# A change to a kernel

A Trainium2 kernel in raw Bass. Each change is traced through the code before it is run; then its result is given, and at the end why.

## The inputs

From the reference program:

~~~python
kernel_name = 'mk_gps_d1_gnn_r8_7c1fde'
~~~

The reference program's inputs, by name, type and shape:

~~~text
x: float32 [2500, 512]
src: int32 [40000]
dst: int32 [40000]
edge_type_10: int32 [40000]
edge_weight: float32 [40000]
L0_gnn_Wq: float32 [2, 512, 512]
L0_gnn_bq: float32 [2, 512]
L0_gnn_Wk: float32 [2, 512, 512]
L0_gnn_bk: float32 [2, 512]
L0_gnn_Wv: float32 [2, 512, 512]
L0_gnn_bv: float32 [2, 512]
L0_gnn_Ws: float32 [2, 512, 512]
L0_gnn_bs: float32 [2, 512]
L0_gnn_W1: float32 [512, 1024]
L0_gnn_b1: float32 [1024]
L0_gnn_W2: float32 [1024, 512]
L0_gnn_b2: float32 [512]
L0_gnn_ln_g: float32 [512]
L0_gnn_ln_b: float32 [512]
L0_mix_W_in: float32 [512, 512]
L0_mix_b_in: float32 [512]
L0_mix_Wq: float32 [64, 32]
L0_mix_Wk: float32 [64, 32]
L0_mix_Wv: float32 [64, 64]
L0_mix_W_out: float32 [512, 512]
L0_mix_b_out: float32 [512]
L0_ffn_w_gate: float32 [1408, 512]
L0_ffn_w_up: float32 [1408, 512]
L0_ffn_w_down: float32 [512, 1408]
~~~

## The kernel

This version passes the check below. Parts that the changes do not touch are left out, as marked.

~~~python
from contextlib import ExitStack
import concourse.bass as bass
from concourse import mybir
P = 128
N = 2500
C = 512
KC = C // P
H = 8
D = C // H
E = 40000
LAYERS = 2
NT = -(-N // P)
NP = NT * P
LAST = N - (NT - 1) * P
ET = -(-E // P)
EK = -(-ET // P)
# ... lines 17 to 19 left out
RUN = G * P
# ... lines 21 to 25 left out
NODES = GN * P
# ... lines 27 to 34 left out
AW = C + H
# ... lines 36 to 42 left out
class Memory:
# ... lines 44 to 50 left out
    def sb(self, name, shape, dt=F32):
        return self.stack.enter_context(self.nc.sbuf_tensor(f"{self.prefix}_{name}", shape, dt))
    def ps(self, name, shape, dt=F32):
        return self.stack.enter_context(self.nc.psum_tensor(f"{self.prefix}_{name}", shape, dt))
    def sem(self, name):
        self.sems.append(self.nc.alloc_semaphore(f"{self.prefix}_{name}"))
        return self.sems[-1]
class Chain:
    def __init__(self, engine, sem, base=0):
        self.engine, self.sem, self.base, self.n = engine, sem, base, 0
# ... lines 61 to 67 left out
def product(pe, out, left, right, start, stop):
    for n, (i, j) in enumerate(((0, 1), (1, 0), (0, 0))):
        last = pe.matmul(out, left[i], right[j], start=start and n == 0, stop=stop and n == 2)
    return last
# ... lines 72 to 82 left out
def make_constants(nc, mem, T):
    T["ident"] = mem.sb("ident", [P, P])
# ... lines 85 to 91 left out
    ident, identb, lane, laneb = T["ident"], T["identb"], T["lane"], T["laneb"]
# ... lines 93 to 132 left out
    T["last"] = mem.sb("last", [P, RUN], BF16)
    T["linked"] = mem.sb("linked", [H, 2 * CH, 2 * CH], BF16)
def order_edges(nc, a, T, ordered):
    with ExitStack() as stack:
        m = Memory(nc, stack, "disorder")
        R, W = 125, E // 125
        here = m.sb("here", [R, W], I32)
        after = m.sb("after", [R, W], I32)
# ... lines 141 to 144 left out
        landed, filled, steps, counted, summed = (m.sem(s) for s in ("landed", "filled", "steps", "counted", "summed"))
# ... lines 146 to 182 left out
        before = m.sb("before", [P, P])
# ... lines 184 to 259 left out
def index_edges(nc, a, T, ordered):
    with ExitStack() as stack:
        m = Memory(nc, stack, "index")
        raw = m.sb("raw", [P, 2, EK, P], I32)
# ... lines 264 to 305 left out
        localised, flat, kept_rows, rows_out = (m.sem(x) for x in ("localised", "flat", "kept_rows", "rows_out"))
        blocks = [(b, min(P, SLOTS - b * P)) for b in range(-(-SLOTS // P))]
        landed, filled, built, step_done, counted, summed, picked, placed, spread_done, turned, ends_done, ends_sum \
            = (m.sem(x) for x in ("landed", "filled", "built", "steps", "counted", "summed", "picked", "placed",
# ... lines 310 to 314 left out
        with nc.Block() as block:
            @block.gpsimd
            def _(pool):
                pool.memset(raw[:, 0, :, :], -1).then_inc(filled, 1)
                pool.memset(raw[:, 1, :, :], 0).then_inc(filled, 1)
# ... lines 320 to 325 left out
            def _(sp):
# ... lines 327 to 343 left out
                for b, n in blocks:
                    sp.dma_start(T["local_rows"][b * P:b * P + n, :], local_rows[0:n, b, :]).then_inc(rows_out, 16)
                sp.wait_ge(rows_out, 16 * len(blocks))
            @block.vector
            def _(vec):
# ... lines 349 to 361 left out
                vec.wait_ge(summed, 1)
# ... lines 363 to 387 left out
                ident = T["ident"][0:NT, 0:NT]
# ... lines 389 to 462 left out
            def _(pe):
# ... lines 464 to 469 left out
                pe.matmul(psb[:], ones[:], low[:], start=True, stop=True).then_inc(summed, 1)
# ... lines 471 to 482 left out
                for n, (g, k) in enumerate(flip_groups):
                    if n >= 2:
                        pe.wait_ge(copied, n - 1)
                    for j in range(k):
                        last = pe.transpose(pst[n % 2][:, j * P:(j + 1) * P], spread[:, (g + j) * P:(g + j + 1) * P],
                                            T["ident"][:])
                    last.then_inc(turned, 1)
# ... lines 490 to 512 stand in the diff
        x_in = [m.sem(f"x_in{b}") for b in range(XB)]
        xn_out = [m.sem(f"xn_out{b}") for b in range(XB)]
        padded, normed = m.sem("padded"), m.sem("normed")
        kv_out = [m.sem(f"kv_out{b}") for b in range(2)]
# ... lines 517 to 523 stand in the diff
        rest = m.sb("rest", [P, KC, P], F32R)
# ... lines 525 to 527 left out
        psW = [m.ps(f"psW{i}", [P, KC, P]) for i in range(2)]
# ... lines 529 to 541 left out
        with nc.Block() as block:
            @block.sync
            def _(sp):
# ... lines 545 to 550 left out
                def store(i):
                    sp.wait_ge(normed, i + 1)
                    sp.dma_start(xn_dram[i * P:(i + 1) * P, :], x[:, i % XB, :]).then_inc(xn_out[i % XB], 16)
                for i in range(XB):
                    load(i)
                for j, n in enumerate(names):
# ... lines 557 to 562 left out
                    sp.dma_start(bias[:, j], a[f"L0_gnn_b{n}"][layer, :].partition_broadcast(P)).then_inc(bias_in, 16)
# ... lines 564 to 570 left out
                def store_unit(u):
# ... lines 572 to 577 left out
                    else:
                        sp.dma_start(ternary["rows"][2][at, 0:C].rearrange("p (c e) -> p c e", e=P), mag[:, u % RAW].bitcast(F32)
                                     ).then_inc(unit_out[u % RAW], 16)
                        sp.wait_ge(rests, f + 1)
                        sp.dma_start(ternary["rows"][2][at, C:2 * C].rearrange("p (c e) -> p c e", e=P), rest[:].bitcast(F32)
                                     ).then_inc(rest_out, 16)
                sp.wait_ge(w_lows, 4 * KC)
# ... lines 585 to 591 stand in the diff
                    if i + XB < NT:
                        sp.wait_ge(turned, i + 1)
                        sp.wait_ge(biased, i + 1)
# ... lines 595 to 602 left out
                    sp.wait_ge(unit_out[b], 16 * len(range(b, UNITS, RAW)))
# ... lines 604 to 609 stand in the diff
            def _(pe):
                def flip(i):
                    pe.wait_ge(normed, i + 1)
                    for k in range(KC):
                        last = pe.transpose(psT[i % 2][:, k * P:(k + 1) * P], x[:, i % XB, k * P:(k + 1) * P], T["ident"][:])
                    last.then_inc(turned, 1)
                def flip_unit(u):
# ... lines 617 to 621 left out
                    for c in range(KC):
                        last = pe.transpose(psW[u % 2][:, c, :], quant[:, u % RAW, c, :], T["ident"][:])
                    last.then_inc(unit_turned, 1)
                flip(0)
                for i in range(NT):
# ... lines 627 to 639 stand in the diff
                        if j == 1:
                            for u in units(i - 1):
                                flip_unit(u)
            @block.scalar
# ... lines 644 to 650 stand in the diff
                        act.wait_ge(unit_out[u % RAW], u // RAW * 16)
# ... lines 652 to 669 left out
                def take(u):
                    act.wait_ge(unit_turned, u + 1)
                    act.copy(mag[:, u % RAW], psW[u % 2][:]).then_inc(taken, 1)
                ln.root(act, 0)
# ... lines 674 to 688 stand in the diff
                    if i:
# ... lines 690 to 696 left out
                    if i:
# ... lines 698 to 709 stand in the diff
                    act.wait_ge(kv_out[b], 32 * (NT // 2))
            @block.vector
            def _(vec):
                def normalise(i):
# ... lines 714 to 717 left out
                    ln.scale(vec, i)
# ... lines 719 to 726 stand in the diff
                    vec.wait_ge(sized, (u + 1) * KC)
# ... lines 728 to 746 left out
                normalise(0)
# ... lines 748 to 774 stand in the diff
                    if i:
                        q_less(i - 1, 0)
                    if i + 2 < NT:
# ... lines 778 to 784 stand in the diff
                    add(i, V_)
# ... lines 786 to 789 left out
                    add(i, Q_)
# ... lines 791 to 793 left out
            def _(pool):
                ln.set_eps(pool)
                pool.wait_ge(bias_in, 16 * 4)
                for i in range(NT):
# ... lines 798 to 800 left out
                    pool.tensor_tensor(enc[:, i % 2, :], x[:, i % XB, :], bias[:, S_, :], ALU.add).then_inc(biased, 1)
                    if i == NT - 1 - XB:
                        pool.wait_ge(turned, i + 1)
# ... lines 804 to 827 stand in the diff
        x_in = [m.sem(f"x_in{b}") for b in range(XB)]
        enc_in = [m.sem(f"enc_in{b}") for b in range(2)]
        combined, steps = m.sem("combined"), m.sem("steps")
        kv_out = [m.sem(f"kv_out{b}") for b in range(2)]
# ... lines 832 to 838 stand in the diff
                def load(i):
                    sp.dma_start(agg[:, i % XB, :], agg_dram[i * P:(i + 1) * P, :]).then_inc(x_in[i % XB], 16)
                    sp.dma_start(x[:, i % XB, :], base_dram[i * P:(i + 1) * P, :]).then_inc(x_in[i % XB], 16)
                def load_enc(i):
                    sp.dma_start(enc[:, i % 2, :], enc_dram[i * P:(i + 1) * P, :]).then_inc(enc_in[i % 2], 16)
                for i in range(XB):
                    load(i)
                for j, n in enumerate(names):
                    for k in range(KC):
# ... lines 848 to 850 left out
                        sp.dma_start(raw[:, i % RAW, :], a[f"L0_gnn_W{n}"][layer, k * P:(k + 1) * P, :]
                                     ).then_inc(w_in[i % RAW], 16)
                    sp.dma_start(bias[:, j], a[f"L0_gnn_b{n}"][layer, :].partition_broadcast(P)).then_inc(bias_in, 16)
# ... lines 854 to 860 stand in the diff
                        load(i + XB)
                    if i + 2 < NT:
                        sp.wait_ge(base_out[i % 2], i // 2 * 16 + 16)
# ... lines 864 to 869 stand in the diff
                    pe.wait_ge(combined, i + 1)
                    for k in range(KC):
                        last = pe.transpose(psT[i % 2][:, k * P:(k + 1) * P], x[:, i % XB, k * P:(k + 1) * P], T["ident"][:])
                    last.then_inc(turned, 1)
                flip(0)
                for i in range(NT):
# ... lines 876 to 888 stand in the diff
            @block.scalar
# ... lines 890 to 907 stand in the diff
            def _(vec):
                def combine_tile(i):
# ... lines 910 to 914 left out
                    c.then(vec.tensor_scalar(den[:], agg[:, i % XB, C:AW], 1e-16, None, ALU.add))
# ... lines 916 to 920 left out
                    vec.tensor_tensor(x[:, i % XB, :], x[:, i % XB, :], agg[:, i % XB, 0:C], ALU.add
# ... lines 922 to 935 stand in the diff
                vec.wait_ge(bias_in, 16 * 4)
                for i in range(NT):
                    b = i % 2
                    if i + 1 < NT:
# ... lines 940 to 958 stand in the diff
                        c.then(vec.tensor_tensor(q, q, part[k], ALU.subtract))
# ... lines 960 to 962 left out
            def _(pool):
                pool.wait_ge(bias_in, 16 * 4)
                for i in range(NT):
                    pool.wait_ge(enc_in[i % 2], i // 2 * 16 + 16)
                    pool.tensor_tensor(enc[:, i % 2, :], enc[:, i % 2, :], bias[:, S_, :], ALU.add).then_inc(biased, 1)
def node_tiles(nc, engine, T, slot, n):
    return nc.values_load_multi_w_load_instructions(T["tile_of"][0:1, bass.ds(slot, n)], engines=[engine.engine],
# ... lines 970 to 976 stand in the diff
        AB = 4
# ... lines 978 to 990 stand in the diff
        rows_at = [y_space[:, cut + k * row_bytes:cut + (k + 1) * row_bytes].bitcast(BF16) for k in range(2)]
        cut += 2 * row_bytes
        hotT = [y_space[:, cut + k * B * P // 2:cut + (k + 1) * B * P // 2].bitcast(BF16) for k in range(2)]
        cut += B * P
        agg = y_space[:, 0:AB * AW].rearrange("p (t w) -> p t w", w=AW)
        pair = y_space[0:H, 0:4 * CH * CH].rearrange("p (a b) -> p a b", a=2 * CH)
        near, rows, run, top = (q_space[:, k * RUN:(k + 1) * RUN] for k in range(4))
        near = near.rearrange("p (g e) -> p g e", e=P)
        wv = q_space[:, 4 * RUN:4 * RUN + R * AW].rearrange("p (r w) -> p r w", w=AW)
        psQ = [m.ps(f"psQ{i}", [P, C]) for i in range(B)]
        psA = m.ps("psA", [P, 2, 2, C])
# ... lines 1002 to 1009 left out
# ... lines 1010 to 1015 stand in the diff
# ... lines 1016 to 1018 left out
        halves = ((0, C // 2), (C // 2, AW))
        by_g = scores[:].rearrange("p (c g h) -> p g c h", c=CH, g=G)
        weights = scores[:].rearrange("p (s h) -> p s h", h=H)
        with nc.Block() as block:
            @block.sync
            def _(sp):
# ... lines 1025 to 1030 stand in the diff
                    if k >= 2:
                        sp.wait_ge(hotT_ready, (k - 1) * (PER_ROWS // B))
# ... lines 1033 to 1041 stand in the diff
                    arrive(ET + t, v_arrived)
# ... lines 1043 to 1062 left out
            def _(vec):
                vec.memset(zeros[:], 0.0).then_inc(blank, 1)
                vec.memset(scores[:, USED * H:], 0.0).then_inc(padded, 1)
# ... lines 1066 to 1075 left out
                for j in range(BATCHES):
# ... lines 1077 to 1080 left out
                    for i in range(B):
# ... lines 1082 to 1084 left out
                        vec.tensor_tensor(prod[:, s % (2 * B), :], psQ[i][:], one(ring[:, bass.ds(arrival % NB, 1), :]),
# ... lines 1086 to 1091 stand in the diff
                                      prod[:, at:at + V, :].rearrange("p i (h d) -> p i h d", h=H), AX.X,
# ... lines 1093 to 1127 left out
                for n, (g, k) in enumerate(parts):
                    s = slice(g * P, (g + k) * P)
                    vec.tensor_tensor(rows[:, s], rows[:, s], top[:, s], ALU.subtract).then_inc(ready, 1)
# ... lines 1131 to 1137 left out
                for s in range(USED):
# ... lines 1139 to 1144 left out
                    if s >= R:
                        vec.wait_ge(summed, s - R + 2)
                    vec.tensor_scalar(hot[:, s % R, :], lane, local[:, s:s + 1], None, ALU.is_equal).then_inc(hots, 1)
                    if s % B == 0:
                        if s >= R:
                            vec.wait_ge(summed, s + B + 1 - R)
# ... lines 1151 to 1162 left out
            def _(act):
# ... lines 1164 to 1177 left out
                for n, (g, k) in enumerate(parts):
                    act.wait_ge(ready, n + 1)
                    act.activation(rows[:, g * P:(g + k) * P], rows[:, g * P:(g + k) * P], ACT.Exp,
                                   scale=float(D) ** -0.5).then_inc(exped, 1)
                act.wait_ge(blank, 1)
                act.sem_inc(evicted, 2)
                for d in range(NT):
                    full = act.value_load(T["full_at"][0:1, d:d + 1], min_val=1, max_val=SLOTS + 1)
                    act.wait_ge(summed, full if d < NT - 1 else USED + 1)
                    if d >= AB:
                        act.wait_ge(agg_out[d % AB], d // AB * 16)
                    for e, (lo, hi) in enumerate(halves):
                        act.copy(agg[:, d % AB, lo:hi], psA[:, d % 2, e, 0:hi - lo]).then_inc(kept, 1)
                    act.wait_ge(kept, 2 * d + 2)
                    act.copy(psA[:, d % 2, :, 0:C // 2 + H], zeros[:]).then_inc(evicted, 1)
                    act.dma_start(agg_dram[d * P:(d + 1) * P, :], agg[:, d % AB, :]).then_inc(agg_out[d % AB], 16)
                for b in range(AB):
# ... lines 1195 to 1206 stand in the diff
                    for i in range(B):
                        if j:
                            pe.wait_ge(multiplied, j * B + i - B + 1)
                        for k in range(3):
# ... lines 1211 to 1216 stand in the diff
                    if n >= 2:
                        pe.wait_ge(in_rows, n - 1)
                    for j in range(k):
                        last = pe.transpose(pst[n % 2][:, j, :], near[:, g + j, :], T["ident"][:])
# ... lines 1221 to 1226 left out
                for n, (g, k) in enumerate(parts):
# ... lines 1228 to 1231 left out
                        pe.wait_ge(stored, n - 1)
# ... lines 1233 to 1238 stand in the diff
                    d = tiles[s % B]
                    pe.wait_ge(hots, s + 1)
                    pe.wait_ge(beside, s // B + 1)
                    pe.wait_ge(weighted, s + 1)
# ... lines 1243 to 1249 stand in the diff
    def __init__(self, nc, m, n, prefix="ln"):
# ... lines 1251 to 1261 left out
    def stats(self, vec, row, turn=0):
# ... lines 1263 to 1268 left out
    def root(self, act, turn=0):
# ... lines 1270 to 1272 left out
        act.activation(self.std[:], self.mv[:, :, 1], ACT.Sqrt, bias=self.eps[:, 0:1]).then_inc(self.have_std, 1)
    def scale(self, vec, turn=0):
# ... lines 1275 to 1280 left out
def turn_group(pe, T, tile, psT, turned, free, wait_free):
# ... lines 1282 to 1285 left out
            last = pe.transpose(psT[n % 2][:, k, :], tile[:, n, k * P:(k + 1) * P], T["ident"][:])
        last.then_inc(turned, 1)
def node_mlp(nc, a, T, y_dram, enc_dram, qT, folded, x3_dram, y3_dram):
    with ExitStack() as stack:
        m = Memory(nc, stack, "mlp")
        FC = F1 // P
        RAW = 4
        raw = m.sb("raw", [P, RAW, C])
# ... lines 1294 to 1298 left out
        enc = m.sb("enc", [P, GN, C])
# ... lines 1300 to 1306 left out
        psT = [m.ps(f"psT{i}", [P, KC, P]) for i in range(2)]
# ... lines 1308 to 1311 left out
        b_in, w_highs, w_lows, x_in, x_biased, mixed, enc_mixed, x3_out, y3_out, enc_used = (
            m.sem(s) for s in ("b_in", "w_highs", "w_lows", "x_in", "x_biased", "mixed", "enc_mixed", "x3_out", "y3_out",
# ... lines 1314 to 1329 left out
        with nc.Block() as block:
            @block.sync
            def _(sp):
# ... lines 1333 to 1335 left out
                for i, (rows, _part) in enumerate(pieces):
# ... lines 1337 to 1341 left out
                    sp.dma_start(raw[:, i % RAW, :], rows).then_inc(w_in[i % RAW], 16)
                sp.dma_start(yres[:], rows_of(y_dram, 0)).then_inc(yres_in, 16)
                sp.dma_start(enc[:], rows_of(enc_dram, 0)).then_inc(enc_in, 16)
# ... lines 1345 to 1352 left out
                def group(g, end):
# ... lines 1354 to 1356 left out
                    if later(g):
                        sp.wait_ge(enc_used, g)
                        sp.dma_start(enc[:], rows_of(enc_dram, g)).then_inc(enc_in, 16)
# ... lines 1360 to 1430 left out
            def _(act):
                def high(g, n):
                    act.wait_ge(turned, g * GN + n + 1)
                    act.copy(yT[:, 0, :, n * P:(n + 1) * P], psT[n % 2][:]).then_inc(yT_high, 1)
                def stage_q(g):
                    act.copy(q[:], qT[:, :, bass.ds(g * NODES, NODES)]).then_inc(q_in, 1)
# ... lines 1437 to 1546 left out
def combine_and_project_slices(nc, a, T, xn_dram, agg_dram, base_dram, y_dram, qT, folded):
    with ExitStack() as stack:
# ... lines 1549 to 1551 left out
        raw = m.sb("raw", [P, KC, C])
# ... lines 1553 to 1557 left out
        xT = m.sb("xT", [P, 2, KC, NODES], F32R)
# ... lines 1559 to 1570 left out
        psT = [m.ps(f"psT{i}", [P, KC, P]) for i in range(2)]
# ... lines 1572 to 1592 left out
        with nc.Block() as block:
# ... lines 1594 to 1725 left out
            def _(act):
# ... lines 1727 to 1744 left out
                def group(g, end):
# ... lines 1746 to 1758 left out
                    for n in range(GN):
                        act.wait_ge(s["projected"], g * GN + n + 1)
                        ps = psQ[n % 2]
# ... lines 1762 to 1859 left out
                    vec.tensor_scalar(kdiag[:, e, :], T["ident"][:], ktop[:, e:e + 1], None, ALU.mult
                                      ).then_inc(s["ktopped"], 1)
# ... lines 1862 to 1882 left out
def gated_ffn(nc, a, T, ternary, x3_dram, y3_dram, out):
    with ExitStack() as stack:
        m = Memory(nc, stack, "ffn")
        W = {"gateT": m.sb("gateT", [P, KC, FFN], F32R), "upT": m.sb("upT", [P, KC, FFN], F32R),
# ... lines 1887 to 1896 left out
        psT = [m.ps(f"psT{i}", [P, KC, P]) for i in range(2)]
        psP = [m.ps(f"psP{i}", [P, NODES]) for i in range(KC)]
# ... lines 1899 to 1909 left out
        with nc.Block() as block:
# ... lines 1911 to 1938 left out
            def _(pe):
# ... lines 1940 to 1949 left out
                def group(g, end):
                    pe.wait_ge(yT_in, g * GN + GN)
                    for f in range(FK):
                        if not later(g):
                            pe.wait_ge(up_in[f], 32)
                        for j, w in enumerate((W["gateT"], W["upT"])):
                            s = (g * FK + f) * 2 + j
                            for k in range(KC):
                                if later(g) or f or j:
                                    pe.wait_ge(scaled if k < 2 else added, 2 * s - 1 + k % 2)
# ... lines 1960 to 1986 left out
            def _(act):
                def high(g, n):
                    act.wait_ge(turned, g * GN + n + 1)
                    act.copy(yT[:, 0, :, n * P:(n + 1) * P], psT[n % 2][:]).then_inc(yT_high, 1)
# ... lines 1991 to 1999 left out
                def smooth(g, f):
                    act.wait_ge(summed, (g * FK + f) * 2 + 1)
                    act.activation(silu[:, f % 2, :], sums[:, f % 2, 0, 0, :], ACT.Silu).then_inc(silued, 1)
                def round_h(g, f):
                    act.wait_ge(multiplied, g * FK + f + 1)
                    act.copy(hT[:, 0, f, :], h[:, f % 2, :]).then_inc(hT_high, 1)
# ... lines 2006 to 2020 left out
            def _(pool):
                def total(g, f, j):
                    pool.wait_ge(added, ((g * FK + f) * 2 + j) * 2 + 2)
                    pool.tensor_tensor(sums[:, f % 2, j, 0, :], sums[:, f % 2, j, 0, :], sums[:, f % 2, j, 1, :],
                                       ALU.add).then_inc(summed, 1)
# ... lines 2026 to 2036 left out
            def _(vec):
# ... lines 2038 to 2043 left out
                def add(g, f, j):
                    s = (g * FK + f) * 2 + j
                    for k in range(2, KC):
                        half = sums[:, f % 2, j, k - 2, :]
                        vec.wait_ge(partial, s * KC + k + 1)
                        vec.wait_ge(scaled, s * 2 + k - 1)
                        vec.scalar_tensor_tensor(out=half, in0=psP[k][:],
                                                 scalar=W["means"][:, j, f * KC + k:f * KC + k + 1],
                                                 in1=half, op0=ALU.mult, op1=ALU.add).then_inc(added, 1)
                def multiply(g, f):
                    vec.wait_ge(silued, g * FK + f + 1)
                    vec.wait_ge(summed, (g * FK + f) * 2 + 2)
# ... lines 2056 to 2086 left out
def gps_layer(nc, a, out):
    with ExitStack() as whole:
        kept = Memory(nc, whole, "kept")
        T = {}
# ... lines 2091 to 2096 stand in the diff
        make_constants(nc, kept, T)
        with ExitStack() as edges:
            share_edges(nc, Memory(nc, edges, "edges"), T)
            ordered = [nc.dram_tensor(n, (ET * P, 1), I32).ap() for n in ("ordered_dst", "ordered_src")]
            order_edges(nc, a, T, ordered)
            index_edges(nc, a, T, ordered)
            for layer in range(LAYERS):
# ... lines 2104 to 2117 stand in the diff
            folded = m.sb("folded", [P, 2, C])
            combine_and_project_slices(nc, a, T, xn, agg_rows, base, y1, qT, folded)
            node_mlp(nc, a, T, y1, xn, qT, folded, x3, y3)
        gated_ffn(nc, a, T, ternary, x3, y3, out)
# ... lines 2122 to 2136 left out
~~~

## The check

Each version is built for the chip and then run in the instruction-level simulator with its race detector on. The run must end, and the outputs must be finite and agree with the reference within bounds. A version can fail by a data race, a semaphore race, a deadlock, NaN or inf, wrong values, a read of memory that it has not written, or a refusal by the build. The simulator fills memory that was never written with NaN and refuses most reads of bytes that still belong to an earlier tile. The race detector takes semaphore waits and drains, with what follows from them, as order. Queue order serves between TensorE's matmuls and transposes, except in the row-tile case below; on another engine it does not order a compute instruction's write after an earlier compute instruction's read, whatever the distance. It also counts as data races, when nothing orders them, two engines on one PSUM bank and 32-partition quadrant, reads included; two matmuls from different row tiles of one tiling mode into one bank and quadrant; and two Pool instructions in which different Q7 cores both read or both write the same 16 partitions, the cores being counted from each operand's start partition. A wait on an engine's compute instruction covers its earlier compute instructions. Most reads of SBUF or PSUM bytes last written under another tensor's name are refused, padding included.

## Change 1, to the kernel above

~~~diff
--- before.py
+++ after.py
@@ -490,23 +490,23 @@
                 pe.wait_ge(ends_done, 1)
                 pe.matmul(pse[:], T["head_of"][:], ends[:].rearrange("p e c -> p (e c)"), start=True,
                           stop=True).then_inc(ends_sum, 1)
-def normalise_project(nc, a, T, xn_dram, k_dram, v_dram, base_dram, ternary):
+def normalise_project(nc, a, T, xn_dram, k_dram, v_dram, base_dram, xT_dram, ternary):
     with ExitStack() as stack:
         layer, XB = 0, 3
         m = Memory(nc, stack, f"proj{layer}")
-        names = ("s", "k", "v", "q")
+        names = ("k", "v", "q", "s")
         RAW = 4
-        S_, K_, V_, Q_ = range(4)
+        K_, V_, Q_, S_ = range(4)
         raw = m.sb("raw", [P, RAW, C])
-        w = m.sb("w", [P, 2, 4 * KC, C], F32R)
+        w = m.sb("w", [P, 2, 3 * KC, C], F32R)
         bias = m.sb("bias", [P, 4, C])
         x = m.sb("x", [P, XB, C])
         ln = LayerNorm(nc, m, 1)
         enc = m.sb("enc", [P, 2, C])
-        xT = m.sb("xT", [P, 2, 2, KC, P], F32R)
+        xT = m.sb("xT", [P, 2, KC, 2, P], F32R)
         out = m.sb("out", [P, 2, 3, C])
         psT = [m.ps(f"psT{i}", [P, KC * P]) for i in range(2)]
-        psP = [m.ps(f"psP{i}", [P, C]) for i in range(4)]
+        psP = [m.ps(f"psP{i}", [P, C]) for i in range(3)]
         w_in = [m.sem(f"w_in{i}") for i in range(RAW)]
         bias_in = m.sem("bias_in")
         w_highs, w_lows, xT_high = (m.sem(s) for s in ("w_highs", "w_lows", "xT_high"))
@@ -517,7 +517,10 @@
         base_out = [m.sem(f"base_out{b}") for b in range(2)]
         turned, xT_ready, projected, ready, split, rounded, biased = (
             m.sem(s) for s in ("turned", "xT_ready", "projected", "ready", "split", "rounded", "biased"))
-        qp = T["q_parts"]
+        xT_out = [m.sem(f"xT_out{b}") for b in range(2)]
+        qp, ws = T["q_parts"], T["ws"]
+        def part_of_w(h, i):
+            return w[:, h, i, :] if i < 3 * KC else ws[:, h, i - 3 * KC, :]
         UNITS = 3 * FK
         quant = raw[:].rearrange("p r (c e) -> p r c e", e=P)
         mag = m.sb("mag", [P, RAW, KC, P], F32R)
@@ -585,7 +588,10 @@
                 for u in units(1):
                     load_unit(u)
                 for i in range(NT):
-                    sp.wait_ge(ready, i * 4 + S_ + 1)
+                    sp.wait_ge(xT_ready, i + 1)
+                    sp.dma_start(xT_dram[i * P:(i + 1) * P, :], xT[:, i % 2].rearrange("p k h n -> p (k h n)").bitcast(F32)
+                                 ).then_inc(xT_out[i % 2], 16)
+                    sp.wait_ge(biased, i + 1)
                     sp.dma_start(base_dram[i * P:(i + 1) * P, :], enc[:, i % 2, :]).then_inc(base_out[i % 2], 16)
                     if i + 2 < NT:
                         store(i + 2)
@@ -604,6 +610,7 @@
                 sp.wait_ge(rest_out, 16 * FK)
                 for b in range(2):
                     sp.wait_ge(base_out[b], 16 * (NT // 2))
+                    sp.wait_ge(xT_out[b], 16 * (NT // 2))
                 for b in range(XB):
                     sp.wait_ge(xn_out[b], 16 * len(range(b, NT, XB)))
             @block.tensor
@@ -627,13 +634,13 @@
                     if i + 1 < NT:
                         flip(i + 1)
                     pe.wait_ge(xT_ready, i + 1)
-                    for j in range(4):
+                    for j in range(3):
                         if i:
-                            pe.wait_ge(ready, i * 4 + j - 3)
+                            pe.wait_ge(ready, i * 3 + j - 2)
                         else:
                             pe.wait_ge(w_lows, (j + 1) * KC)
                         for k in range(KC):
-                            last = product(pe, psP[j][:], [xT[:, i % 2, h, k, :] for h in range(2)],
+                            last = product(pe, psP[j][:], [xT[:, i % 2, k, h, :] for h in range(2)],
                                            [w[:, h, j * KC + k, :] for h in range(2)],
                                            start=(k == 0), stop=(k == KC - 1))
                         last.then_inc(projected, 1)
@@ -644,7 +651,9 @@
             def _(act):
                 def high(i):
                     act.wait_ge(turned, i + 1)
-                    act.copy(xT[:, i % 2, 0].rearrange("p k n -> p (k n)"), psT[i % 2][:]).then_inc(xT_high, 1)
+                    if i >= 2:
+                        act.wait_ge(xT_out[i % 2], i // 2 * 16)
+                    act.copy(xT[:, i % 2, :, 0, :], psT[i % 2][:].rearrange("p (k n) -> p k n", k=KC)).then_inc(xT_high, 1)
                 def size(u):
                     act.wait_ge(unit_in[u % RAW], u // RAW * 16 + 16)
                     if u >= RAW:
@@ -674,15 +683,15 @@
                 ln.root(act, 1)
                 for i in range(4 * KC):
                     act.wait_ge(w_in[i % RAW], i // RAW * 16 + 16)
-                    act.copy(w[:, 0, i, :], raw[:, i % RAW, :]).then_inc(w_highs, 1)
+                    act.copy(part_of_w(0, i), raw[:, i % RAW, :]).then_inc(w_highs, 1)
                     if i == KC - 1:
                         high(0)
                 def q_part(i, k):
                     if k:
                         act.wait_ge(split, i * 2 + k)
                     else:
-                        act.wait_ge(ready, i * 4 + Q_ + 1)
-                    act.copy(qp[:, k, i, :], out[:, i % 2, Q_ - 1, :]).then_inc(rounded, 1)
+                        act.wait_ge(ready, i * 3 + Q_ + 1)
+                    act.copy(qp[:, k, i, :], out[:, i % 2, Q_, :]).then_inc(rounded, 1)
                 for i in range(NT):
                     if i + 1 < NT:
                         high(i + 1)
@@ -698,12 +707,12 @@
                         q_part(i - 1, 2)
                     for u in units(i - 1):
                         take(u)
-                    act.wait_ge(ready, i * 4 + K_ + 1)
-                    act.dma_start(k_dram[i * P:(i + 1) * P, :], out[:, i % 2, K_ - 1, :]).then_inc(kv_out[i % 2], 16)
+                    act.wait_ge(ready, i * 3 + K_ + 1)
+                    act.dma_start(k_dram[i * P:(i + 1) * P, :], out[:, i % 2, K_, :]).then_inc(kv_out[i % 2], 16)
                     for u in units(i):
                         sign(u)
-                    act.wait_ge(ready, i * 4 + V_ + 1)
-                    act.dma_start(v_dram[i * P:(i + 1) * P, :], out[:, i % 2, V_ - 1, :]).then_inc(kv_out[i % 2], 16)
+                    act.wait_ge(ready, i * 3 + V_ + 1)
+                    act.dma_start(v_dram[i * P:(i + 1) * P, :], out[:, i % 2, V_, :]).then_inc(kv_out[i % 2], 16)
                 for k in range(3):
                     q_part(NT - 1, k)
                 for b in range(2):
@@ -719,8 +728,8 @@
                     ln.apply(vec, 0, x[:, i % XB, :], x[:, i % XB, :]).then_inc(normed, 1)
                 def low(i):
                     vec.wait_ge(xT_high, i + 1)
-                    vec.tensor_tensor(xT[:, i % 2, 1].rearrange("p k n -> p (k n)"), psT[i % 2][:],
-                                      xT[:, i % 2, 0].rearrange("p k n -> p (k n)").bitcast(F32),
+                    vec.tensor_tensor(xT[:, i % 2, :, 1, :], psT[i % 2][:].rearrange("p (k n) -> p k n", k=KC),
+                                      xT[:, i % 2, :, 0, :].bitcast(F32),
                                       ALU.subtract).then_inc(xT_ready, 1)
                 sizes = Chain(vec, sizing)
                 def size_up(u):
@@ -748,27 +757,23 @@
                 normalise(1)
                 for i in range(4 * KC):
                     vec.wait_ge(w_highs, i + 1)
-                    vec.tensor_tensor(w[:, 1, i, :], raw[:, i % RAW, :], w[:, 0, i, :].bitcast(F32),
+                    vec.tensor_tensor(part_of_w(1, i), raw[:, i % RAW, :], part_of_w(0, i).bitcast(F32),
                                       ALU.subtract).then_inc(w_lows, 1)
                     if i == KC - 1:
                         low(0)
                 vec.wait_ge(bias_in, 16 * 4)
                 def q_less(i, k):
-                    q = out[:, i % 2, Q_ - 1, :]
+                    q = out[:, i % 2, Q_, :]
                     vec.wait_ge(rounded, i * 3 + k + 1)
                     vec.tensor_tensor(q, q, qp[:, k, i, :], ALU.subtract).then_inc(split, 1)
                 def add(i, j):
                     b = i % 2
-                    vec.wait_ge(projected, i * 4 + j + 1)
-                    if j == S_:
-                        vec.wait_ge(biased, i + 1)
-                        vec.tensor_tensor(enc[:, b, :], psP[j][:], enc[:, b, :], ALU.add).then_inc(ready, 1)
-                        return
+                    vec.wait_ge(projected, i * 3 + j + 1)
                     if i >= 2 and j == K_:
                         vec.wait_ge(kv_out[b], i // 2 * 32)
                     if i >= 2 and j == Q_:
                         vec.wait_ge(rounded, (i - 1) * 3)
-                    vec.tensor_tensor(out[:, b, j - 1, :], psP[j][:], bias[:, j, :], ALU.add).then_inc(ready, 1)
+                    vec.tensor_tensor(out[:, b, j, :], psP[j][:], bias[:, j, :], ALU.add).then_inc(ready, 1)
                 for i in range(NT):
                     if i + 1 < NT:
                         low(i + 1)
@@ -778,7 +783,6 @@
                         normalise(i + 2)
                     if i:
                         q_less(i - 1, 1)
-                    add(i, S_)
                     add(i, K_)
                     for u in units(i):
                         size_up(u)
@@ -804,24 +808,24 @@
                         pool.wait_ge(xn_out[i % XB], i // XB * 16 + 16)
                         pool.wait_ge(biased, i + 1)
                         pool.memset(x[:, i % XB, :], 0.0).then_inc(padded, 1)
-def combine_project(nc, a, T, agg_dram, enc_dram, k_dram, v_dram, base_dram):
+def combine_project(nc, a, T, agg_dram, enc_dram, k_dram, v_dram, base_dram, xT_dram):
     with ExitStack() as stack:
         layer, XB = 1, 3
         m = Memory(nc, stack, f"proj{layer}")
-        names = ("s", "k", "v", "q")
+        names = ("k", "v", "q", "s")
         RAW = 4
-        S_, K_, V_, Q_ = range(4)
+        K_, V_, Q_, S_ = range(4)
         raw = m.sb("raw", [P, RAW, C])
-        w = m.sb("w", [P, 2, 4 * KC, C], F32R)
+        w = m.sb("w", [P, 2, 3 * KC, C], F32R)
         bias = m.sb("bias", [P, 4, C])
         x = m.sb("x", [P, XB, C])
         agg = m.sb("agg", [P, XB, AW])
         den = m.sb("den", [P, H])
         enc = m.sb("enc", [P, 2, C])
-        xT = m.sb("xT", [P, 2, 2, KC, P], F32R)
+        xT = m.sb("xT", [P, 2, KC, 2, P], F32R)
         out = m.sb("out", [P, 2, 3, C])
         psT = [m.ps(f"psT{i}", [P, KC * P]) for i in range(2)]
-        psP = [m.ps(f"psP{i}", [P, C]) for i in range(4)]
+        psP = [m.ps(f"psP{i}", [P, C]) for i in range(3)]
         w_in = [m.sem(f"w_in{i}") for i in range(RAW)]
         bias_in = m.sem("bias_in")
         w_highs, w_lows, xT_high = (m.sem(s) for s in ("w_highs", "w_lows", "xT_high"))
@@ -832,7 +836,10 @@
         base_out = [m.sem(f"base_out{b}") for b in range(2)]
         turned, xT_ready, projected, ready, split, biased = (
             m.sem(s) for s in ("turned", "xT_ready", "projected", "ready", "split", "biased"))
-        qp = T["q_parts"]
+        xT_out = [m.sem(f"xT_out{b}") for b in range(2)]
+        qp, ws = T["q_parts"], T["ws"]
+        def part_of_w(h, i):
+            return w[:, h, i, :] if i < 3 * KC else ws[:, h, i - 3 * KC, :]
         with nc.Block() as block:
             @block.sync
             def _(sp):
@@ -854,7 +861,10 @@
                 load_enc(0)
                 load_enc(1)
                 for i in range(NT):
-                    sp.wait_ge(ready, i * 4 + S_ + 1)
+                    sp.wait_ge(xT_ready, i + 1)
+                    sp.dma_start(xT_dram[i * P:(i + 1) * P, :], xT[:, i % 2].rearrange("p k h n -> p (k h n)").bitcast(F32)
+                                 ).then_inc(xT_out[i % 2], 16)
+                    sp.wait_ge(biased, i + 1)
                     sp.dma_start(base_dram[i * P:(i + 1) * P, :], enc[:, i % 2, :]).then_inc(base_out[i % 2], 16)
                     if i + XB < NT:
                         sp.wait_ge(turned, i + 1)
@@ -864,6 +874,7 @@
                         load_enc(i + 2)
                 for b in range(2):
                     sp.wait_ge(base_out[b], 16 * (NT // 2))
+                    sp.wait_ge(xT_out[b], 16 * (NT // 2))
             @block.tensor
             def _(pe):
                 def flip(i):
@@ -876,13 +887,13 @@
                     if i + 1 < NT:
                         flip(i + 1)
                     pe.wait_ge(xT_ready, i + 1)
-                    for j in range(4):
+                    for j in range(3):
                         if i:
-                            pe.wait_ge(ready, i * 4 + j - 3)
+                            pe.wait_ge(ready, i * 3 + j - 2)
                         else:
                             pe.wait_ge(w_lows, (j + 1) * KC)
                         for k in range(KC):
-                            last = product(pe, psP[j][:], [xT[:, i % 2, h, k, :] for h in range(2)],
+                            last = product(pe, psP[j][:], [xT[:, i % 2, k, h, :] for h in range(2)],
                                            [w[:, h, j * KC + k, :] for h in range(2)],
                                            start=(k == 0), stop=(k == KC - 1))
                         last.then_inc(projected, 1)
@@ -890,18 +901,20 @@
             def _(act):
                 def high(i):
                     act.wait_ge(turned, i + 1)
-                    act.copy(xT[:, i % 2, 0].rearrange("p k n -> p (k n)"), psT[i % 2][:]).then_inc(xT_high, 1)
+                    if i >= 2:
+                        act.wait_ge(xT_out[i % 2], i // 2 * 16)
+                    act.copy(xT[:, i % 2, :, 0, :], psT[i % 2][:].rearrange("p (k n) -> p k n", k=KC)).then_inc(xT_high, 1)
                 for i in range(4 * KC):
                     act.wait_ge(w_in[i % RAW], i // RAW * 16 + 16)
-                    act.copy(w[:, 0, i, :], raw[:, i % RAW, :]).then_inc(w_highs, 1)
+                    act.copy(part_of_w(0, i), raw[:, i % RAW, :]).then_inc(w_highs, 1)
                     if i == KC - 1:
                         high(0)
                 for i in range(NT):
                     if i + 1 < NT:
                         high(i + 1)
                     for j, dram in ((K_, k_dram), (V_, v_dram)):
-                        act.wait_ge(ready, i * 4 + j + 1)
-                        act.dma_start(dram[i * P:(i + 1) * P, :], out[:, i % 2, j - 1, :]).then_inc(kv_out[i % 2], 16)
+                        act.wait_ge(ready, i * 3 + j + 1)
+                        act.dma_start(dram[i * P:(i + 1) * P, :], out[:, i % 2, j, :]).then_inc(kv_out[i % 2], 16)
                 for b in range(2):
                     act.wait_ge(kv_out[b], 32 * (NT // 2))
             @block.vector
@@ -922,14 +935,14 @@
                                       ).then_inc(combined, 1)
                 def low(i):
                     vec.wait_ge(xT_high, i + 1)
-                    vec.tensor_tensor(xT[:, i % 2, 1].rearrange("p k n -> p (k n)"), psT[i % 2][:],
-                                      xT[:, i % 2, 0].rearrange("p k n -> p (k n)").bitcast(F32),
+                    vec.tensor_tensor(xT[:, i % 2, :, 1, :], psT[i % 2][:].rearrange("p (k n) -> p k n", k=KC),
+                                      xT[:, i % 2, :, 0, :].bitcast(F32),
                                       ALU.subtract).then_inc(xT_ready, 1)
                 combine_tile(0)
                 combine_tile(1)
                 for i in range(4 * KC):
                     vec.wait_ge(w_highs, i + 1)
-                    vec.tensor_tensor(w[:, 1, i, :], raw[:, i % RAW, :], w[:, 0, i, :].bitcast(F32),
+                    vec.tensor_tensor(part_of_w(1, i), raw[:, i % RAW, :], part_of_w(0, i).bitcast(F32),
                                       ALU.subtract).then_inc(w_lows, 1)
                     if i == KC - 1:
                         low(0)
@@ -940,19 +953,15 @@
                         low(i + 1)
                     if i + 2 < NT:
                         combine_tile(i + 2)
-                    for j in range(4):
-                        vec.wait_ge(projected, i * 4 + j + 1)
-                        if j == S_:
-                            vec.wait_ge(biased, i + 1)
-                            vec.tensor_tensor(enc[:, b, :], psP[j][:], enc[:, b, :], ALU.add).then_inc(ready, 1)
-                            continue
+                    for j in range(3):
+                        vec.wait_ge(projected, i * 3 + j + 1)
                         if i >= 2 and j == K_:
                             vec.wait_ge(kv_out[b], i // 2 * 32)
-                        vec.tensor_tensor(out[:, b, j - 1, :], psP[j][:], bias[:, j, :], ALU.add).then_inc(ready, 1)
+                        vec.tensor_tensor(out[:, b, j, :], psP[j][:], bias[:, j, :], ALU.add).then_inc(ready, 1)
                     c = Chain(vec, split, i * 5)
-                    q = out[:, b, Q_ - 1, :]
+                    q = out[:, b, Q_, :]
                     part = [qp[:, k, i, :] for k in range(3)]
-                    vec.wait_ge(ready, i * 4 + Q_ + 1)
+                    vec.wait_ge(ready, i * 3 + Q_ + 1)
                     for k in range(2):
                         c.then(vec.tensor_scalar(part[k], q, 1.0, None, ALU.mult))
                         c.wait()
@@ -970,7 +979,7 @@
                                                     min_val=0, max_val=NT - 1)[1]
 def slot_number(engine, numbers, slot, first):
     return engine.value_load(numbers[0:1, slot:slot + 1], min_val=first, max_val=first + ET - 1)
-def edge_attention(nc, a, T, layer, k_dram, v_dram, agg_dram, q_space, y_space, scores):
+def edge_attention(nc, a, T, layer, k_dram, v_dram, xT_dram, base_dram, agg_dram, q_space, y_space, scores):
     with ExitStack() as stack:
         m = Memory(nc, stack, f"edge{layer}")
         B, V, R = 4, 2, 8
@@ -978,13 +987,16 @@
         BATCHES = USED // B
         PER_ROWS = 8
         ring = m.sb("ring", [P, NB, C])
-        hot = m.sb("hot", [P, R, P])
+        hot = m.sb("hot", [P, R, P], F32R)
+        sum_rows = m.sb("sum_rows", [P, 2, C])
         zeros = m.sb("zeros", [P, 2, C // 2 + H])
         ends = m.sb("ends", [P, 2, CH])
         best = m.sb("best", [H, 2 * CH])
         back = m.sb("back", [P, 2, CH])
         shared = m.sb("shared", [P, 2])
-        qp = T["q_parts"]
+        qp, ws = T["q_parts"], T["ws"]
+        XS = R // 2
+        xT = hot[:].rearrange("p (n h) e -> p n h e", h=2)
         prod = y_space[:, 0:2 * B * C].rearrange("p (i c) -> p i c", c=C)
         cut = 2 * B * C
         row_bytes = PER_ROWS * P // 2
@@ -1010,6 +1022,10 @@
         nearby, turned, in_rows, steps, ends_done, ends_in, best_done, best_out, ready, exped, returned, stored = (
             m.sem(x) for x in ("nearby", "turned", "in_rows", "steps", "ends_done", "ends_in", "best_done", "best_out",
                                "ready", "exped", "returned", "stored"))
+        xT_in = [m.sem(f"xT_in{n}") for n in range(XS)]
+        rows_ready = [m.sem(f"rows_ready{b}") for b in range(2)]
+        rows_out = [m.sem(f"rows_out{b}") for b in range(2)]
+        skipped, added = m.sem("skipped"), m.sem("added")
         laned, staged, hots, beside, weighted, summed, blank, evicted, kept = (
             m.sem(x) for x in ("laned", "staged", "hots", "beside", "weighted", "summed", "blank", "evicted", "kept"))
         agg_out = [m.sem(f"agg_out{b}") for b in range(AB)]
@@ -1025,6 +1041,20 @@
                 def arrive(n, signal):
                     sp.wait_ge(landed[(n + 1) % NB], n // NB * 16 + 16 if (n + 1) % NB else (n + 1) // NB * 16)
                     sp.sem_inc(signal, 1)
+                def load_slices(n):
+                    if n >= XS:
+                        sp.wait_ge(skipped, n - XS + 1)
+                    i, k = divmod(n, KC)
+                    sp.dma_start(xT[:, n % XS].bitcast(F32),
+                                 xT_dram[i * P:(i + 1) * P, k * 2 * P:(k + 1) * 2 * P].rearrange("p (h e) -> p h e", h=2)
+                                 ).then_inc(xT_in[n % XS], 16)
+                def load_base(i):
+                    if i >= 2:
+                        sp.wait_ge(rows_out[i % 2], i // 2 * 16)
+                    sp.dma_start(sum_rows[:, i % 2, :], base_dram[i * P:(i + 1) * P, :]).then_inc(rows_ready[i % 2], 16)
+                def store_base(i):
+                    sp.wait_ge(added, i + 1)
+                    sp.dma_start(base_dram[i * P:(i + 1) * P, :], sum_rows[:, i % 2, :]).then_inc(rows_out[i % 2], 16)
                 BLOCKS = -(-USED // PER_ROWS)
                 for k in range(BLOCKS):
                     n = min(PER_ROWS, USED - k * PER_ROWS)
@@ -1033,9 +1063,17 @@
                     sp.dma_start(rows_at[k % 2][:, 0:n * P].rearrange("p (u e) -> p u e", u=n),
                                  T["local_rows"][k * PER_ROWS:k * PER_ROWS + n, :].partition_broadcast(P)
                                  ).then_inc(rows_in[k % 2], 16)
+                    for n in (2 * k, 2 * k + 1):
+                        if n < NT * KC:
+                            load_slices(n)
+                    if k % 2 == 0 and k >= 2:
+                        load_base(k // 2 - 1)
+                    if k % 2 == 1 and k >= 5:
+                        store_base(k // 2 - 2)
                     if k:
                         for t in range((k - 1) * PER_ROWS, min(k * PER_ROWS, ET) if k < BLOCKS - 1 else ET):
                             arrive(t, k_arrived)
+                store_base(NT - 1)
                 sp.wait_ge(stored, len(parts))
                 sp.sem_inc(v_arrived, V_FIRST - 1)
                 for t in range(ET):
@@ -1086,6 +1124,12 @@
                                           ALU.mult).then_inc(multiplied, 1)
                         if s + 1 < USED:
                             arrival = slot_number(vec, T["k_arrival"], s + 1, 1)
+                    if j % KC == 0 and 0 < j <= NT * KC:
+                        t = j // KC - 1
+                        vec.wait_ge(skipped, j)
+                        vec.wait_ge(rows_ready[t % 2], t // 2 * 16 + 16)
+                        vec.tensor_tensor(sum_rows[:, t % 2, :], psA[:, t % 2, 0, :], sum_rows[:, t % 2, :], ALU.add
+                                          ).then_inc(added, 1)
                     vec.wait_ge(multiplied, j * B + V)
                     at = j * B % (2 * B)
                     vec.tensor_reduce(scores[:, j * B * H:(j * B + V) * H],
@@ -1195,12 +1239,6 @@
                     act.wait_ge(agg_out[b], 16 * (NT // AB))
             @block.tensor
             def _(pe):
-                pe.wait_ge(blank, 1)
-                for bank in range(2):
-                    for e in range(2):
-                        last = pe.matmul(psA[:, bank, e, 0:C // 2 + H], T["ident"][:], zeros[:, e, :], start=True,
-                                         stop=True)
-                last.then_inc(summed, 1)
                 for j in range(BATCHES):
                     tiles = node_tiles(nc, pe, T, j * B, B)
                     pe.wait_ge(hotT_ready, j + 1)
@@ -1211,6 +1249,17 @@
                             last = pe.matmul(psQ[i][:], hotT[j % 2][:, i * P:(i + 1) * P],
                                              one(qp[:, k, bass.ds(tiles[i], 1), :]), start=(k == 0), stop=(k == 2))
                         last.then_inc(queried, 1)
+                        if j < NT * KC and i < 3:
+                            t, k = divmod(j, KC)
+                            if i == 0:
+                                pe.wait_ge(xT_in[j % XS], j // XS * 16 + 16)
+                                if k == 0 and t >= 2:
+                                    pe.wait_ge(added, t - 1)
+                            left, right = ((0, 1), (1, 0), (0, 0))[i]
+                            last = pe.matmul(psA[:, t % 2, 0, :], xT[:, j % XS, left, :], ws[:, right, k, :],
+                                             start=(k == 0 and i == 0), stop=(k == KC - 1 and i == 2))
+                            if i == 2:
+                                last.then_inc(skipped, 1)
                 pe.wait_ge(multiplied, USED)
                 for n, (g, k) in enumerate(parts):
                     pe.wait_ge(nearby, n + 1)
@@ -1233,6 +1282,13 @@
                     for j in range(k):
                         last = pe.transpose(pst[n % 2][:, j, :], rows[:, (g + j) * P:(g + j + 1) * P], T["ident"][:])
                     last.then_inc(returned, 1)
+                pe.wait_ge(blank, 1)
+                pe.wait_ge(added, NT)
+                for bank in range(2):
+                    for e in range(2):
+                        last = pe.matmul(psA[:, bank, e, 0:C // 2 + H], T["ident"][:], zeros[:, e, :], start=True,
+                                         stop=True)
+                last.then_inc(summed, 1)
                 for s in range(USED):
                     if s % B == 0:
                         tiles = node_tiles(nc, pe, T, s, B)
@@ -1243,7 +1299,7 @@
                     pe.wait_ge(evicted, d + 1)
                     for e, (lo, hi) in enumerate(halves):
                         last = pe.matmul(psA[:, bass.ds(d % 2, 1), e, 0:hi - lo].rearrange("p o w -> p (o w)"),
-                                         hot[:, s % R, :], wv[:, s % R, lo:hi], start=False, stop=True,
+                                         hot[:, s % R, :].bitcast(F32), wv[:, s % R, lo:hi], start=False, stop=True,
                                          skip_group_check=True)
                     last.then_inc(summed, 1)
 class LayerNorm:
@@ -2091,6 +2147,7 @@
         xn, k, v, base, y1, x3, y3 = (nc.dram_tensor(n, (NP, C), F32).ap() for n in (
             "xn_rows", "k_rows", "v_rows", "base_rows", "y1_rows", "x3_rows", "y3_rows"))
         agg_rows = nc.dram_tensor("agg_rows", (NP, AW), F32).ap()
+        xT = nc.dram_tensor("xT_rows", (NP, KC * 2 * P), F32).ap()
         ternary = {"means": kept.sb("means", [P, 2, FK * KC]),
                    "rows": [nc.dram_tensor(n, (FFN, C if n != "down_rows" else 2 * C), F32).ap()
                             for n in ("gate_rows", "up_rows", "down_rows")]}
@@ -2104,14 +2161,15 @@
                 with ExitStack() as stack:
                     m = Memory(nc, stack, f"layer{layer}")
                     q_space = m.sb("q_space", [P, 3 * NT * C // 2])
+                    T["ws"] = m.sb("ws", [P, 2, KC, C], F32R)
                     T["q_parts"] = q_space[:].bitcast(BF16).rearrange("p (k t c) -> p k t c", k=3, t=NT)
                     if layer:
-                        combine_project(nc, a, T, agg_rows, xn, k, v, base)
+                        combine_project(nc, a, T, agg_rows, xn, k, v, base, xT)
                     else:
-                        normalise_project(nc, a, T, xn, k, v, base, ternary)
-                    y_space = m.sb("y_space", [P, NT * AW])
+                        normalise_project(nc, a, T, xn, k, v, base, xT, ternary)
+                    y_space = m.sb("y_space", [P, 11 * C])
                     scores = m.sb("scores", [P, SLOTS * H])
-                    edge_attention(nc, a, T, layer, k, v, agg_rows, q_space, y_space, scores)
+                    edge_attention(nc, a, T, layer, k, v, xT, base, agg_rows, q_space, y_space, scores)
         with ExitStack() as stack:
             m = Memory(nc, stack, "mix")
             qT = m.sb("qT", [P, 2, NP])
~~~

### Trace

1. The hunks, in order.
- normalise_project: name order becomes k, v, q, s. `w` shrinks to 3*KC, `xT` becomes `[P, 2, KC, 2, P]`, `psP` drops to three, `xT_out` is added, and `part_of_w` routes chunks 12..15 to `T["ws"]`.
- Its sp loop stores xT and then enc. pe, act and vec go from four products to three.
- combine_project: the same set of edits.
- edge_attention: `hot` becomes F32R and is viewed as `xT` with XS=4 slots. `sum_rows` and the semaphores `xT_in`, `rows_ready`, `rows_out`, `skipped`, `added` are new.
- sp gains load_slices, load_base and store_base. vec gains an add from psA. pe gains the skip product, and the zeroing of psA moves later.
- gps_layer: DRAM `xT_rows`, SBUF `ws`, and `y_space` of 11*C words.

2. Projection counts. `ready` rises three times per tile, in the order K, V, Q. pe waits `i * 3 + j - 2`: at i=1, j=0 that is 1, which is K of tile 0; at i=19, j=2 it is 57, which is Q of tile 18. For Q of tile 0, act's `ready` wait is 3. At i=0, `w_lows` of (j+1)*KC gives 4, 8, 12, matching chunks k, v, q. All counts agree.

3. Can act's `high(i)` overwrite xT while something still reads it? Slot i%2 held tile i-2. pe flips tile i after the products of tile i-2 in its own queue, so `turned` i+1 covers those reads. The DMA reader is covered by `act.wait_ge(xT_out[i % 2], i // 2 * 16)`: i=2 needs 16 and i=19 needs 144. vec's low half follows `xT_high`, so it inherits both. The store waits `xT_ready`, which follows both halves. The end wait of `16 * (NT // 2)` = 160 matches ten stores per slot.

4. Does the new sp order lock up? high(i+1) needs the store of tile i-1, which sp issues at the top of trip i-1. store(i+2) needs normalise(i+2), which comes after low(i+1), and that needs that earlier store. `biased` comes from Pool and no longer depends on a product. No cycle appears in the printed lines.

5. Layout. xT_dram row p holds (k h n). A slice reads columns `k * 2 * P:(k + 1) * 2 * P` as (h, e), so `xT[:, slot, left, :]` is the high or low half of chunk k. The pairs (0,1), (1,0), (0,0) match `product`. `ws` is written in both halves by `part_of_w` in the projection and outlives that Memory. base is now enc plus bias S_, and the product is added afterwards, so the sum agrees.

6. Sizes. by_g, turned to partitions, suggests CH*H=128, CH=16 and SLOTS=336; ET+NT-1 suggests USED=332. These are inferred, since the defining lines are left out. They give BATCHES=83 and BLOCKS=42. y_space needs 4096 + 1024 + 512 = 5632 words, exactly 11*C. agg needs 2080 and pair 1024, so both fit. Edge SBUF changes by +16384 +4096 -19072 = +1408 bytes; the total cannot be formed.

7. Skip product. Batch j takes slice j, loaded in sp block j//2, and `xT_in` wait `j // XS * 16 + 16` matches: j=0 gives 16, j=79 gives 320. Slot reuse waits `skipped` n-3. psA[:, t%2, 0, :] is one whole bank. pe returns to it at t>=2 after `added` t-1, which is the add of tile t-2. While vec reads one bank, pe writes the other. psQ groups lie in other banks, so `start` does not clear bits of this group.

8. vec's add at j=4 waits `skipped` 4 and `rows_ready[0]` 16; at j=80 it waits 80 and `rows_ready[1]` 160. load_base(t) stands in block 2t+2. That block needs hotT, skips and, from t=2, the base store of tile t-2, all from earlier batches, so sp reaches it before vec blocks there. The loop's last odd block, 41, stores tile 18, and `store_base(NT - 1)` stores tile 19. No lock is visible.

9. hot reuse. `hot[:, s % R, :]` is later written by vec, which by then has waited `skipped` 80, covering all pe reads and the slice loads before them. Its reader bitcasts it to F32, matching wv. Zeroing of psA waits `added` 20 and precedes the slot loop, so `summed` still starts at 1.

10. Who waits for the last base stores? Each store increments `rows_out[i % 2]` by 16, ten times per slot, so each ends at 160. The only wait is in load_base: `sp.wait_ge(rows_out[i % 2], i // 2 * 16)`. Its largest values are at i=18 and i=19, both 144, covering stores 16 and 17. Stores 18 and 19 have no wait. `rows_out` is new in this function, so left-out unchanged lines cannot wait on it. By contrast kv_out, xT_out, base_out and agg_out each get a full end wait.

11. Consequence. In layer 1, combine_project's load reads `base_dram[i * P:(i + 1) * P, :]` for i=18 and 19, with no wait for the full count of `rows_out` before it. The Trainium skill's DMA page says two DMAs through the same engine are not ordered and that only the full completion count shows that data has landed. Being on SP for both store and load is therefore no order. An engine barrier at the Block end would order instructions, not the landing of these SP DMAs. The stores' reads of sum_rows likewise have no full wait of their own before later tenants of those bytes. The elided Memory exit may also clear the semaphore, but its lines are not printed.

12. Weighing. Projection counts, skip-product order and bank use close. The missing 160 on `rows_out` leaves two DRAM writes without a full wait of their own before layer 1's reads on every schedule. Forecast: a data race on base_rows tiles 18 and 19. The remaining doubt is whether the block end, or a later wait on that queue, counts as covering these DMAs.

Verdict before the run: it fails with a data race (chance of passing: 27 in 100).

### Result

The version failed with a semaphore race.

~~~text
SemaphoreRace: Pool (I-46072) clears semaphore 159:edge0_rows_out0 from 160 to 0 but is not ordered after these increments of it, which may then land after it:
  SP (I-4809) (incremented it to 160)
~~~

## Trying a fix

Step 10 found this: edge0_rows_out0 reaches 160 with the store of tile 18, while `load_base` waits for at most 144. Pool clears it unordered. Slot 1, tile 19, has the same gap. Both need a full wait of 160 after `store_base(NT - 1)`.

~~~diff
--- before.py
+++ after.py
@@ -1075,4 +1075,6 @@
                             arrive(t, k_arrived)
                 store_base(NT - 1)
+                for b in range(2):
+                    sp.wait_ge(rows_out[b], 16 * (NT // 2))
                 sp.wait_ge(stored, len(parts))
                 sp.sem_inc(v_arrived, V_FIRST - 1)
~~~

Each slot gets ten stores, so 160 is exact and both last stores are issued before the waits. The K arrivals are already signalled there, so no lock should follow. The waits order the Pool clear and layer 1's reads of base_rows after the data. `xT_in` and `rows_ready` are already awaited to 320 and 160. The remaining risk is a later fault that this message hid, in layer 1 or the V phase. Chance of passing: 86 in 100.

The patched version passed the check.

The run confirms that waiting for 160 on both semaphores clears the message and that no later fault shows in this check; the patched version was not run on a chip. It does not test the wait on slot 1 alone. The patch cures the fault.

## Why change 1 failed

The rule comes from the message: a clear must be ordered after the increments of its semaphore that are made before it, which may otherwise land after it. Before the change edge_attention stored nothing to `base_dram`; the projections stored it, and their ends wait for the full count of `base_out`. The clearing code is not printed.

A run on a chip could go wrong. The Trainium skill's DMA page says only the full completion count means the data has landed. An increment after the clear would leave a stale count. Without the wait, no wait for the full count of the stores of base tiles 18 and 19 stands before layer 1's loads of those tiles. Much work lies between, so harm is possible rather than certain, and no chip run tested it.

The trace in hindsight. Step 10 found the cause: "Stores 18 and 19 have no wait." Step 11 then followed the data, in DRAM and in `sum_rows`, and put the semaphore aside: "The elided Memory exit may also clear the semaphore, but its lines are not printed." Step 12 ranked a data race on `base_rows` first. It did not weigh that a clear at the end of edge_attention would come before that later read. `Memory.sem` gathers every semaphore in `self.sems`, and the printed end waits `wait_ge(kv_out[b], 32 * (NT // 2))` and `wait_ge(agg_out[b], 16 * (NT // AB))` wait for the final value of their semaphores. With the semaphore race in the check's list of failures, these pointed to a clear when the Memory closes, before layer 1 loads anything.

Step 12's "on every schedule" for the DRAM pair was not shown by any run. The patched version's wait covers both stores before layer 1's reads too.

To carry over. When a change adds increments of semaphores in a scope that clears them, compare each semaphore's final count with the largest wait that comes before the clear. If the last increments are unwaited and nothing else orders the clear after them, the clear races with them, and it can be reported before a later reader of the data.
